# A change to a kernel

A Trainium2 kernel in raw Bass. Each change is traced through the code before it is run; then its result is given, and at the end why.

## The inputs

From the reference program:

~~~python
kernel_name = 'mk_decoder_preln_d4_seqx_r8_3357f6'
~~~

The reference program's inputs, by name, type and shape:

~~~text
x: float32 [8, 128, 128]
ctx_1024: float32 [8, 128, 128]
mask_BxSxS2_bf0: bool [8, 128, 128]
L0_attn_Wq: float32 [128, 1024]
L0_attn_Wkv: float32 [128, 64]
L0_attn_null_kv: float32 [64]
L0_attn_Wout: float32 [1024, 128]
L0_xattn_Wk: float32 [128, 128]
L0_xattn_bk: float32 [128]
L0_xattn_Wq: float32 [128, 128]
L0_xattn_bq: float32 [128]
L0_xattn_Wv: float32 [128, 128]
L0_xattn_bv: float32 [128]
L0_xattn_W1: float32 [128, 512]
L0_xattn_b1: float32 [512]
L0_xattn_W2: float32 [512, 128]
L0_xattn_b2: float32 [128]
L0_ffn_w_gate: float32 [512, 128]
L0_ffn_w_up: float32 [512, 128]
L0_ffn_w_down: float32 [128, 512]
L1_attn_in_proj_w: float32 [644, 128]
L1_attn_conv_w: float32 [384, 4]
L1_attn_conv_b: float32 [384]
L1_attn_init_states: float32 [4, 64, 64]
L1_attn_dt_bias: float32 [4]
L1_attn_A_log: float32 [4]
L1_attn_D: float32 [4]
L1_attn_norm_w: float32 [256]
L1_attn_out_proj_w: float32 [128, 256]
L1_xattn_wq_w: float32 [128, 128]
L1_xattn_wq_b: float32 [128]
L1_xattn_wk_w: float32 [128, 128]
L1_xattn_wk_b: float32 [128]
L1_xattn_wv_w: float32 [128, 128]
L1_xattn_wv_b: float32 [128]
L1_xattn_wo_w: float32 [128, 128]
L1_xattn_wo_b: float32 [128]
L1_ffn_router_scale: float32 [128]
L1_ffn_router_w: float32 [128, 8]
L1_ffn_gating_w: float32 [8, 2, 256, 128]
L1_ffn_linear_w: float32 [8, 256, 128]
L1_ffn_per_expert_scale: float32 [8]
L2_attn_Wq: float32 [128, 768]
L2_attn_Wk: float32 [128, 768]
L2_attn_Wv: float32 [128, 1536]
L2_attn_Wg: float32 [128, 1536]
L2_attn_Wo: float32 [1536, 128]
L2_attn_conv_q: float32 [768, 4]
L2_attn_conv_k: float32 [768, 4]
L2_attn_conv_v: float32 [1536, 4]
L2_attn_Wgk: float32 [128, 12]
L2_attn_Wb: float32 [128, 12]
L2_attn_b_b: float32 [12]
L2_attn_A_log: float32 [12]
L2_attn_dt_bias: float32 [12]
L2_attn_g_norm_weight: float32 [128]
L2_xattn_w_q: float32 [128, 128]
L2_xattn_b_q: float32 [128]
L2_xattn_w_k: float32 [128, 128]
L2_xattn_b_k: float32 [128]
L2_xattn_w_v: float32 [128, 128]
L2_xattn_b_v: float32 [128]
L2_xattn_w_o: float32 [128, 128]
L2_xattn_b_o: float32 [128]
L2_ffn_router_w: float32 [64, 128]
L2_ffn_correction_bias: float32 [64]
L2_ffn_up_w: float32 [64, 128, 64]
L2_ffn_down_w: float32 [64, 64, 128]
L2_ffn_shared_up_w: float32 [128, 256]
L2_ffn_shared_down_w: float32 [256, 128]
L3_attn_w_r: float32 [128, 128]
L3_attn_w_k: float32 [128, 128]
L3_attn_w_v: float32 [128, 128]
L3_attn_w_g: float32 [128, 128]
L3_attn_w_o: float32 [128, 128]
L3_attn_time_maa_k: float32 [128]
L3_attn_time_maa_v: float32 [128]
L3_attn_time_maa_r: float32 [128]
L3_attn_time_maa_g: float32 [128]
L3_attn_time_decay: float32 [16]
L3_attn_time_faaaa: float32 [16]
L3_attn_ln_g: float32 [128]
L3_attn_ln_b: float32 [128]
L3_xattn_Wq: float32 [128, 128]
L3_xattn_Wk: float32 [128, 128]
L3_xattn_Wv: float32 [128, 128]
L3_xattn_Wo: float32 [128, 128]
L3_ffn_W1: float32 [8, 128, 512]
L3_ffn_b1: float32 [8, 512]
L3_ffn_W2: float32 [8, 512, 128]
L3_ffn_b2: float32 [8, 128]
L3_ffn_Wr: float32 [128, 8]
L3_ffn_br: float32 [8]
~~~

## The kernel

This version passes the check below. Parts that the changes do not touch are left out, as marked.

~~~python
import numpy as np
import concourse.bass as bass
from concourse import mybir
F32 = mybir.dt.float32
BF16 = mybir.dt.bfloat16
U8 = mybir.dt.uint8
ALU = mybir.AluOpType
ACT = mybir.ActivationFunctionType
X = mybir.AxisListType.X
B, T, D = 8, 128, 128
H, HD = 16, 8
TOK = B * T
HALF = 512
# ... lines 14 to 21 left out
def pipeline(engine, step, per, lag, units=None):
# ... lines 23 to 43 left out
    def sb(self, name, shape, dtype=F32):
        return self.nc.alloc_sbuf_tensor(f"{self.name}_{name}", shape, dtype)
# ... lines 46 to 51 left out
        at, rows, cols = self.places[name]
# ... lines 53 to 55 left out
def bc(ap, axis, n):
    a = ap.unsqueeze(axis)
    shape = list(a.shape)
    shape[axis] = n
    return a.to_broadcast(shape)
def rows_of(ap, n):
    return ap.rearrange("p (a b) -> p a b", a=n)
# ... lines 63 to 91 left out
def begin(nc, g, loads):
    with nc.Block() as block:
# ... lines 94 to 99 left out
            def _(dve):
                dve.wait_ge(g.const.loaded, 16)
                nc.vector.tensor_copy(g.ident_bf[:], g.ident)
                for i in range(4):
                    part = slice(32 * i, 32 * i + 32)
                    nc.vector.tensor_copy(g.corner_bf[part, :], g.ident[part, part])
# ... lines 106 to 111 stand in the diff
class Norm:
    def __init__(self, nc, g, st, ahead=False, name="norm_"):
        self.nc, self.g = nc, g
        name = "ahead_" if ahead else name
        (self.var_ready, self.rstd_ready, self.h_ready, self.turned, self.hT_kept) = (
            st.sem(name + s) for s in ("var_ready", "rstd_ready", "h_ready", "turned", "hT_kept"))
# ... lines 118 to 126 left out
    def take_moments(self, dve, half, eps=1e-5):
# ... lines 128 to 136 left out
        b = slice(4 * half, 4 * half + 4)
        nc.vector.tensor_scalar(self.var[:, b], self.moments[:, b, 1], eps, None, ALU.add).then_inc(self.var_ready, 1)
    def invert(self, pool, half):
        if half < self.rooted:
            return
        b = slice(4 * half, 4 * half + 4)
        pool.wait_ge(self.var_ready, half + 1 - self.rooted)
        self.nc.gpsimd.tensor_tensor(self.rstd[:, b], self.var[:, b], self.power[:, b], ALU.pow).then_inc(self.rstd_ready, 1)
    def scale(self, dve, half):
# ... lines 146 to 150 left out
        for n in range(4 * half, 4 * half + 4):
            nc.vector.tensor_scalar(g.h[:, n, :], g.x[:, n, :], self.moments[:, n, 0:1], self.rstd[:, n:n + 1],
                                    ALU.subtract, ALU.mult).then_inc(self.h_ready, 1)
    def turn(self, pe, half, bank):
        if half < self.kept:
            return
        for j in range(4):
            if half >= self.scaled:
                pe.wait_ge(self.h_ready, 4 * (half - self.scaled) + j + 1)
            last = self.nc.tensor.transpose(bank[:, j * T:(j + 1) * T], self.g.h[:, 4 * half + j, :], self.g.ident)
        last.then_inc(self.turned, 1)
    def await_turned(self, engine, half):
        if half >= self.kept:
            engine.wait_ge(self.turned, half + 1 - self.kept)
    def keep(self, act, half, bank):
# ... lines 166 to 168 left out
        self.nc.scalar.activation(self.g.hT[:, half * HALF:(half + 1) * HALF], bank[:], ACT.Copy).then_inc(self.hT_kept, 1)
# ... lines 170 to 172 left out
def multi_query_attention(nc, g, w, st):
    NH, DH, Q = 16, 64, 4
    UNITS = B * NH // Q
    SCALE = DH ** -0.5
    W = T + 2
    norm, ahead = Norm(nc, g, st), Norm(nc, g, st, ahead=True)
    qT, kvT, kv = st.sb("qT", [128, NH // 2, TOK]), st.sb("kvT", [128, B, W]), st.sb("kv", [T, B, DH])
    causal, null_wide = st.sb("causal", [T, W], BF16), st.sb("null_wide", [128, T])
    top, shift, sums, inv = (st.sb(s, [T, 4, Q]) for s in ("top", "shift", "sums", "inv"))
    p, pT, oT = st.sb("p", [T, 4, Q, W]), st.sb("pT", [T, 3, Q * T]), st.sb("oT", [128, 4, 2 * T])
    (made, kept_act, kept_dve, null_ready, null_done, scored, shifted, exped, inverted, normed, turned, pT_kept_act,
     pT_kept_dve, mixed, oT_kept, projected, added) = (
        st.sem(s) for s in ("made", "kept_act", "kept_dve", "null_ready", "null_done", "scored", "shifted", "exped",
                            "inverted", "normed", "turned", "pT_kept_act", "pT_kept_dve", "mixed", "oT_kept",
                            "projected", "added"))
    bank = g.bank
# ... lines 189 to 208 left out
    def queries(i):
        j, half = (Q0.index(i), 0) if i in Q0 else (Q1.index(i), 1)
        return qT[:, j, half * HALF:(half + 1) * HALF]
# ... lines 212 to 216 left out
    with nc.Block() as block:
# ... lines 218 to 240 left out
        def _(pe):
            def make(i, lhsT, half):
                if i >= 4:
                    await_kept(pe, i - 4)
                nc.tensor.matmul(part(i)[:], lhsT, g.hT[:, half * HALF:(half + 1) * HALF], start=True, stop=True).then_inc(made, 1)
# ... lines 246 to 255 left out
            def scores(s):
# ... lines 257 to 267 left out
                if s >= 3:
                    pe.wait_ge(exped, s - 2)
                for a in range(2):
                    nc.tensor.matmul(bank[k + a][:, 0:2 * W], g.ident_bf[:], bc(causal[:], 1, 2), start=True, stop=False,
                                     skip_group_check=True)
                for j in range(2):
                    for a in range(2):
                        last = nc.tensor.matmul(bank[k + a][:, j * W:(j + 1) * W],
                                                qT[64 * a:64 * a + 64, 2 * q + j, n * T:(n + 1) * T],
                                                kvT[64 * a:64 * a + 64, n, :], start=False, stop=True,
                                                skip_group_check=True)
                last.then_inc(scored, 1)
            def turn(m):
# ... lines 281 to 285 left out
                last.then_inc(turned, 1)
            def mix(m):
# ... lines 288 to 295 left out
                last.then_inc(mixed, 1)
            def project(h):
                if h in LAST_OUT:
                    pe.wait_ge(oT_kept, 2 * h + 2)
                    pe.wait_ge(exped, (30, 32, 32)[h - 13])
# ... lines 301 to 336 left out
            def turn_context(half):
                if half == 0:
                    pe.wait_ge(g.ctx_loaded, 16)
                    pe.wait_ge(exped, 31)
# ... lines 341 to 343 left out
            for s in range(2, UNITS + 6):
# ... lines 345 to 352 left out
                if s == 32:
                    pe.wait_ge(exped, 30)
# ... lines 355 to 364 left out
        def _(act):
            def keep_hT(half):
                act.wait_ge(norm.turned, half + 1)
                nc.scalar.activation(g.hT[:, half * HALF:(half + 1) * HALF], part(3 * half)[:], ACT.Copy).then_inc(kept_act, 1)
# ... lines 369 to 371 left out
            def weigh(s):
                act.wait_ge(shifted, s + 1)
                if s >= 4:
                    act.wait_ge(turned, s - 3)
                k = 2 * (s % 3)
                for a in range(2):
                    for j in range(2):
                        i = 2 * a + j
                        last = nc.scalar.activation(p[:, s % 4, i, 0:T + 1], bank[k + a][:, j * W:j * W + T + 1], ACT.Exp,
                                                    bias=shift[:, s % 4, i:i + 1], scale=SCALE,
                                                    accum_out=sums[:, s % 4, i:i + 1])
                last.then_inc(exped, 1)
            def keep_turned(m):
                act.wait_ge(turned, m + 1)
                if m >= 3:
                    act.wait_ge(mixed, m - 2)
# ... lines 388 to 407 left out
            for half in range(2):
                act.wait_ge(ctx_turned, half + 1)
                nc.scalar.activation(g.ctxT[:, half * HALF:(half + 1) * HALF], bank[half][:], ACT.Copy)
        @block.vector
        def _(dve):
            def keep_keys(i, half):
                dve.wait_ge(made, MADE.index(i) + 1)
                nc.vector.tensor_copy(keys(half), rows_of(part(i)[:], 4)).then_inc(kept_dve, 1)
# ... lines 416 to 418 left out
            def keep_values(i, half):
                dve.wait_ge(made, MADE.index(i) + 1)
                nc.vector.tensor_tensor(kv[:, 4 * half:4 * half + 4, :], rows_of(part(i)[:, 0:4 * DH], 4),
                                        bc(w["null_row"][:, 0:DH], 1, 4), ALU.subtract).then_inc(kept_dve, 1)
            def find_shift(s):
                dve.wait_ge(scored, s + 1)
                nc.vector.tensor_reduce(top[:, s % 4, :].rearrange("p (a j) -> p a j", a=2), both_banks(s), X, ALU.max)
                dve.drain()
                nc.vector.tensor_scalar(shift[:, s % 4, :], top[:, s % 4, :], -SCALE, None, ALU.mult).then_inc(shifted, 1)
            def invert(m):
                dve.wait_ge(exped, m + 1)
                nc.vector.reciprocal(inv[:, m % 4, :], sums[:, m % 4, :]).then_inc(inverted, 1)
            def keep_turned(m):
                dve.wait_ge(turned, m + 1)
                if m >= 3:
                    dve.wait_ge(mixed, m - 2)
                nc.vector.tensor_copy(pT[:, m % 3, :], tps[:]).then_inc(pT_kept_dve, 1)
            def keep_mixed(m):
                dve.wait_ge(mixed, m + 1)
# ... lines 438 to 467 left out
            for s in range(2, UNITS + 6):
# ... lines 469 to 481 left out
                if s == 29:
                    dve.wait_ge(norm.turned, 2)
                    ahead.scale(dve, 0)
    g.norm_scaled, g.norm_kept = 1, 1
def small_head_attention(nc, g, w, st, scale, keys_from, shared_mask=None, per_sequence=False, out_weight=None):
    LAST = B + 4
    G = 4
    split = Norm.is_kept(g)
    FIRST = HALF // 2 if split else HALF
    carries = out_weight is not None
# ... lines 492 to 510 stand in the diff
    k_bank_too = bank[3]
    masked = per_sequence or shared_mask is not None
    if per_sequence:
        places = st.sb("places", [128, 4, T], BF16)
    elif masked:
# ... lines 516 to 518 left out
    mix, o_bank, top_bank = bank[0], bank[1][:, 0:T], bank[3][:, 0:T]
    turned_bank, out_bank = bank[4], bank[5][:, 0:D]
    hT_bank, q_bank, k_bank, v_bank = (bank[0], bank[4]), (bank[2], bank[7]), (bank[1], bank[6]), (bank[7], bank[5])
    keys_here = keys_from is g.hT
    last_bias = "bo" in w.places and out_weight is not None
    def half_of(t, half):
        return t[:, half * HALF:(half + 1) * HALF]
    with nc.Block() as block:
# ... lines 527 to 530 left out
        def _(pool):
            def scale_mask(n):
                nc.gpsimd.tensor_scalar(g.mask_parts[:, n, :, :], g.mask8[:, n, :, :], NEG, None, ALU.mult).then_inc(mask_ready, 1)
            if per_sequence:
                nc.gpsimd.memset(places[:], 0.0)
                pool.drain()
                for m in range(4):
# ... lines 538 to 547 stand in the diff
                scale_mask(0)
                scale_mask(1)
            for b in range(4):
                nc.gpsimd.memset(values[:, b, :, :], 0.0)
            pool.drain()
            nc.gpsimd.memset(counters[:, 0:32, :], 1.0).then_inc(cleared, 1)
            for b in range(4, B):
                nc.gpsimd.memset(values[:, b, :, :], 0.0)
            pool.drain()
            nc.gpsimd.memset(counters[:, 32:64, :], 1.0).then_inc(cleared, 1)
            if per_sequence:
# ... lines 559 to 566 stand in the diff
            if per_sequence:
                for n in range(5, B):
                    scale_mask(n)
            if carries:
                ahead.invert(pool, 0)
        @block.tensor
        def _(pe):
            def make_first_keys():
                nc.tensor.matmul(k_bank[0][:, 0:FIRST], w["wk"], keys_from[:, 0:FIRST], start=True, stop=True).then_inc(k_made, 1)
                if split:
                    nc.tensor.matmul(k_bank_too[:, 0:HALF - FIRST], w["wk"], keys_from[:, FIRST:HALF],
                                     start=True, stop=True).then_inc(k_made_too, 1)
            def make_more_keys():
                nc.tensor.matmul(k_bank[1][:], w["wk"], half_of(keys_from, 1), start=True, stop=True).then_inc(k_made, 1)
            def make_values(half):
                nc.tensor.matmul(v_bank[half][:], g.ident, bc(w["bv"], 1, 4), start=True, stop=False, skip_group_check=True)
                for j in range(4):
                    b = 4 * half + j
                    last = nc.tensor.matmul(v_bank[half][:, j * D:(j + 1) * D], g.ctxT[:, b * T:(b + 1) * T], w["wv"],
                                            start=False, stop=True, skip_group_check=True)
                last.then_inc(v_made, 1)
            def make_queries(half):
                norm.await_kept(pe, half)
                if half == 1:
                    pe.wait_ge(v_kept, 1)
                nc.tensor.matmul(q_bank[half][:], w["wq"], half_of(g.hT, half), start=True, stop=True).then_inc(q_made, 1)
            def turn_shared_mask():
                nc.tensor.matmul(mask_banks[0][:, 0:T], shared_mask, g.ident_bf[:], start=True, stop=True).then_inc(mask_made, 1)
                pe.wait_ge(copies_ready, 1)
# ... lines 596 to 598 left out
                last.then_inc(mask_made, 1)
            def repeat_turned_mask():
                pe.wait_ge(mask_kept, 1)
                for m in range(4):
                    last = nc.tensor.matmul(mask_banks[2][:, m * T:(m + 1) * T], copies[:, m, :, :].rearrange("p i q -> p (i q)"),
                                            mask_turned[:], start=True, stop=True)
                last.then_inc(mask_made, 1)
# ... lines 606 to 619 stand in the diff
                    pe.wait_ge(oT_kept, n - 3)
                if per_sequence:
                    if n == 0:
                        pe.wait_ge(places_ready, 1)
                    pe.wait_ge(mask_ready, n + 1)
                    for m in range(4):
                        for i in range(G):
                            rows = slice(32 * i, 32 * i + 32)
                            nc.tensor.matmul(score[i][:], places[rows, m, :], bc(g.mask_parts[rows, n, m, :], 1, 4),
                                             start=(m == 0), stop=False, skip_group_check=True)
                elif masked:
                    if n == 0:
                        pe.wait_ge(mask_kept, 3)
                    for m in range(4):
                        for i in range(G):
                            rows = slice(32 * i, 32 * i + 32)
                            nc.tensor.matmul(rows_of(score[i][:], 4)[:, :, 32 * m:32 * m + 32], by_key[rows, m, :],
# ... lines 637 to 650 stand in the diff
                if n >= 2:
                    pe.wait_ge(normed, n - 1)
                if n >= 4 and out_weight is not None:
                    pe.wait_ge(added, n - 3)
                if masked:
                    for m in range(4):
                        for i in range(G):
                            rows = slice(32 * i, 32 * i + 32)
                            part = g.mask_parts[rows, n, m, :] if per_sequence else by_query[rows, m, :]
                            nc.tensor.matmul(rows_of(flip[i][:], 4)[:, :, 32 * m:32 * m + 32], part,
                                             bc(g.corner_bf[rows, :], 1, 4), start=(m == 0), stop=False, skip_group_check=True)
                for r in range(4):
# ... lines 663 to 677 stand in the diff
                    pe.wait_ge(topped, G * (n + 2) + 1)
                for R in range(2):
                    for s in range(2):
                        for j in range(4):
                            h = 8 * R + 2 * j + s
                            last = nc.tensor.matmul(mix[32 * j:32 * j + 32, R * T:(R + 1) * T], values[:, n, h, :],
                                                    pT[:, n % 2, h, :], start=(s == 0), stop=(s == 1))
                last.then_inc(mixed, 1)
            def turn_out(n):
                pe.wait_ge(normed, n + 1)
                if n + 3 < B:
                    pe.wait_ge(topped, G * (n + 3) + 2)
                if n >= 1:
                    pe.wait_ge(oT_kept, n)
                nc.tensor.transpose(o_bank, o[:].rearrange("p m s d -> p (m s d)"), g.ident).then_inc(o_turned, 1)
            def turn_top(n):
                pe.wait_ge(topped, G * (n + 1))
                nc.tensor.transpose(top_bank, top[:], g.ident).then_inc(top_turned, 1)
            def project(n):
                pe.wait_ge(oT_kept, n + 1)
                if n + 3 < B:
                    pe.wait_ge(exped, G * (n + 3) + 2)
# ... lines 700 to 702 left out
            def turn_mixed(n):
                pe.wait_ge(raw_kept, n + 1)
                if n + 1 < B:
                    pe.wait_ge(exped, G * (n + 1) + 1)
                if n >= 1:
                    pe.wait_ge(normed, n)
                for R in range(2):
                    last = nc.tensor.transpose(turned_bank[:, R * T:(R + 1) * T], raw[:, R, :], g.ident)
                last.then_inc(turned, 1)
# ... lines 712 to 728 left out
            if shared_mask is not None:
                pe.wait_ge(mask_kept, 3)
# ... lines 731 to 740 left out
            for k in range(1, LAST):
# ... lines 742 to 753 left out
                if carries and k == B + 1:
                    ahead.turn(pe, 0, score[2])
# ... lines 756 to 758 left out
        def _(act):
            def keep_keys():
                act.wait_ge(shift_ready, 1)
                act.wait_ge(k_made, 1)
                for r in range(4):
                    nc.scalar.activation(ks[:, r, 0:FIRST], k_bank[0][:, 0:FIRST], ACT.Identity, bias=shift[:, r:r + 1],
# ... lines 765 to 771 stand in the diff
            def keep_values(half):
                act.wait_ge(cleared, half + 1)
                act.wait_ge(v_made, half + 1)
                nc.scalar.activation(slots[:, 32 * half:32 * half + 32], v_bank[half][:].rearrange("p (m s d) -> p m s d", s=2, d=HD),
                                     ACT.Copy).then_inc(v_kept, 1)
            def weigh(n, banks):
                if n >= 2:
                    act.wait_ge(mixed, n - 1)
                for i in banks:
                    act.wait_ge(flipped, G * n + i + 1)
                    nc.scalar.activation(pT[:, n % 2, 4 * i:4 * i + 4, :], rows_of(flip[i][:], 4), ACT.Exp,
                                         scale=scale).then_inc(exped, 1)
# ... lines 784 to 786 left out
            def keep_raw(n):
                act.wait_ge(mixed, n + 1)
                nc.scalar.activation(raw[:], rows_of(mix[:, 0:2 * T], 2), ACT.Copy).then_inc(raw_kept, 1)
# ... lines 790 to 806 left out
            for k in range(1, LAST):
# ... lines 808 to 815 left out
                if carries and k == B + 2:
                    ahead.keep(act, 0, score[2])
        @block.vector
        def _(dve):
            def keep_shared_mask():
                nc.vector.tensor_copy(copies[:], bc(g.ident_bf[:].rearrange("p (m q) -> p m q", m=4), 2, 4)).then_inc(copies_ready, 1)
                for m, (out, cols) in enumerate(((mask_turned[:], T), (by_query[:].rearrange("p m k -> p (m k)"), HALF),
                                                 (by_key[:].rearrange("p m k -> p (m k)"), HALF))):
                    dve.wait_ge(mask_made, m + 1)
                    nc.vector.tensor_copy(out, mask_banks[m][:, 0:cols]).then_inc(mask_kept, 1)
            def keep_keys():
                dve.wait_ge(shift_ready, 1)
                dve.wait_ge(k_made_too, 1)
                for r in range(4):
                    nc.vector.tensor_scalar(ks[:, r, FIRST:HALF], k_bank_too[:, 0:HALF - FIRST], g.in_group[:, r:r + 1], shift[:, r:r + 1],
                                            ALU.mult, ALU.add).then_inc(k_kept_by_dve, 1)
            def find_top(n):
                if n >= 1:
# ... lines 834 to 844 stand in the diff
                nc.vector.reciprocal(inv[:], heads[:, :, 2 * HD:2 * HD + 2])
                dve.drain()
                nc.vector.tensor_tensor(o[:], heads[:, :, 0:2 * HD].rearrange("p m (s d) -> p m s d", s=2),
                                        bc(inv[:], 3, HD), ALU.mult).then_inc(normed, 1)
            def add(n):
                if n == 0 and last_bias:
                    dve.wait_ge(biased, 1)
                dve.wait_ge(projected, n + 1)
                nc.vector.tensor_tensor(g.x[:, n, :], g.x[:, n, :], out_bank, ALU.add).then_inc(added, 1)
            if shared_mask is not None:
                keep_shared_mask()
            if split:
                keep_keys()
            norm.take_moments(dve, 0)
# ... lines 859 to 864 stand in the diff
                    dve.drain()
                    ahead.take_moments(dve, 0)
                if carries and k == 9:
                    norm.await_turned(dve, 1)
                    ahead.scale(dve, 0)
# ... lines 870 to 875 stand in the diff
                    normalise(k - 2)
    if carries:
        g.norm_scaled, g.norm_kept = 1, 1
    return oT, ks
def cross_attention(nc, g, w, st):
    small_head_attention(nc, g, w, st, HD ** -0.5, g.ctxT, out_weight=w["wo"])
def masked_cross_attention(nc, g, w, st):
    small_head_attention(nc, g, w, st, HD ** -0.5, g.ctxT, per_sequence=True, out_weight=w["wo"])
def attention_with_mlp(nc, g, w, st):
    NJ = 4
    bank = g.bank
# ... lines 887 to 889 left out
    ternary, rows = TernaryWeights(nc, g, st), QuantisedRows(nc, g, st)
    with nc.Block() as block:
# ... lines 892 to 895 left out
        def _(pe):
            def raise_to(m):
# ... lines 898 to 900 left out
                nc.tensor.matmul(bank[m % 6][:], w["w1"][:, j * 128:(j + 1) * 128],
                                 oT[:, half * HALF:(half + 1) * HALF], start=True, stop=True).then_inc(up, 1)
# ... lines 903 to 924 left out
        def _(act):
            for m in range(2 * NJ):
                j, half = m % NJ, m // NJ
                act.wait_ge(up, m + 1)
                nc.scalar.activation(hid[:, j, half * HALF:(half + 1) * HALF], bank[m % 6][:], ACT.Gelu,
                                     bias=w["b1"][:, j:j + 1]).then_inc(kept, 1)
        @block.vector
        def _(dve):
            def add(half):
                b = slice(4 * half, 4 * half + 4)
                dve.wait_ge(down, half + 1)
                nc.vector.tensor_tensor(g.x[:, b, :], g.x[:, b, :], rows_of(bank[6 + half][:], 4), ALU.add)
# ... lines 937 to 951 left out
class TernaryWeights:
    def __init__(self, nc, g, st):
        self.nc, self.g, self.w = nc, g, g.packs["L0_ffn"]
        self.rowsum, self.unit_inv = st.sb("rowsum", [128, 3]), st.sb("unit_inv", [128, 3])
        self.wf = st.sb("wf", [128, 3, HALF])
        self.summed, self.means, self.unit_ready = (st.sem(s) for s in ("rows_summed", "means", "unit_ready"))
    def sum_rows(self, dve):
        nc, w, rowsum = self.nc, self.w, self.rowsum
        dve.wait_ge(w.loaded, 16)
        for j, name in enumerate(("gate", "up", "down")):
            nc.vector.tensor_reduce(rowsum[:, j:j + 1], w[name], X, ALU.add, apply_absolute_value=True)
        dve.drain()
        nc.vector.tensor_scalar(rowsum[:], rowsum[:], 1.0 / (HALF * D), None, ALU.mult).then_inc(self.summed, 1)
# ... lines 965 to 967 left out
    def round_weights(self, dve, bank):
# ... lines 969 to 977 left out
        nc.vector.tensor_scalar(wf[:], wf[:], ROUND, ROUND, ALU.add, ALU.subtract)
# ... lines 979 to 1007 left out
class SoftmaxRouter:
    E = 8
    def __init__(self, nc, g, w, st):
        self.nc, self.g, self.w = nc, g, w
        E = self.E
# ... lines 1013 to 1015 left out
        self.made, self.centered, self.exped, self.routed, self.combine_turned, self.combT_kept, self.biases = (
            st.sem(s) for s in ("made", "centered", "exped", "routed", "combine_turned", "combT_kept", "biases"))
# ... lines 1018 to 1039 left out
    def scalar(self, act):
        act.wait_ge(self.centered, 1)
        self.nc.scalar.activation(self.logit[:], self.logit[:], ACT.Exp).then_inc(self.exped, 1)
    def keep_weights(self, act):
        act.wait_ge(self.combine_turned, 1)
        for half in range(2):
# ... lines 1046 to 1048 left out
    def vector(self, dve):
# ... lines 1050 to 1059 left out
        nc.vector.tensor_tensor(logit[:], logit[:], best[:, :, 0:1].to_broadcast([T, B, E]),
                                ALU.subtract).then_inc(self.centered, 1)
        dve.wait_ge(self.exped, 1)
# ... lines 1063 to 1071 left out
        for half in range(2):
            b = slice(4 * half, 4 * half + 4)
            self.nc.vector.tensor_tensor(self.g.x[:, b, :], self.g.x[:, b, :], rows_of(self.g.bank[6 + half][:], 4), ALU.add)
class RenormedRouter:
    E = 8
    def __init__(self, nc, g, w, st):
        self.nc, self.g, self.w = nc, g, w
        E = self.E
# ... lines 1080 to 1084 left out
        self.power_set, self.squared, self.rms_ready, self.router_ready, self.made, self.centered, self.exped = (
            st.sem(s) for s in ("power_set", "squared", "rms_ready", "router_ready", "made", "centered", "exped"))
# ... lines 1087 to 1099 left out
    def scalar(self, act):
        act.wait_ge(self.centered, 1)
        self.nc.scalar.activation(self.logit[:], self.logit[:], ACT.Exp).then_inc(self.exped, 1)
# ... lines 1103 to 1113 left out
    def vector(self, dve):
# ... lines 1115 to 1125 left out
        nc.vector.tensor_tensor(logit[:], logit[:], best[:, :, 0:1].to_broadcast([T, B, E]),
                                ALU.subtract).then_inc(self.centered, 1)
        dve.wait_ge(self.exped, 1)
# ... lines 1129 to 1141 left out
class GroupedRouter:
    E, G, SCALE = 64, 8, 2.5
    def __init__(self, nc, g, w, st):
        self.nc, self.g, self.w = nc, g, w
        E, G = self.E, self.G
        self.combine = st.sb("combine", [T, B, E])
        self.score, self.biased, self.chosen, self.rest = (st.sb(s, [T, B, E]) for s in ("score", "biased", "chosen", "rest"))
# ... lines 1149 to 1169 left out
    def score_groups(self, dve, half):
        nc, G = self.nc, self.G
        score, biased, chosen, rest = (self.of(t, half) for t in (self.score, self.biased, self.chosen, self.rest))
# ... lines 1173 to 1188 left out
        nc, G = self.nc, self.G
# ... lines 1190 to 1205 left out
    def choose_experts(self, dve, half):
        nc = self.nc
        biased, rest, best = (self.of(t, half) for t in (self.biased, self.rest, self.best))
# ... lines 1209 to 1214 left out
    def weigh_experts(self, dve, half):
        nc = self.nc
        score, chosen, rest, combine = (self.of(t, half) for t in (self.score, self.chosen, self.rest, self.combine))
# ... lines 1218 to 1231 left out
def many_experts(nc, g, w, st):
    SHARED, TILES, AHEAD, BATCH, RING = 2, 32, 20, 4, 3
# ... lines 1234 to 1236 left out
    bank = g.bank
# ... lines 1238 to 1243 left out
        st.sem(s) for s in ("hidden", "relued", "squared", "weighed", "summed", "y_kept", "y_turned", "share_turned",
                            "share_kept", "share_written"))
# ... lines 1246 to 1248 left out
        half, j = k // PER_HALF, k % PER_HALF
        return half, j < SHARED, (TILES + j if j < SHARED else j - SHARED)
    def weighed_before(k):
        half, j = k // PER_HALF, k % PER_HALF
# ... lines 1253 to 1400 left out
def gated_experts(nc, g, w, st):
    E, TILES = 8, 2
    norm, route = Norm(nc, g, st), RenormedRouter(nc, g, w, st)
    bank = g.bank
# ... lines 1405 to 1498 left out
def wide_experts(nc, g, w, st):
    E, TILES = 8, 4
    norm, route = Norm(nc, g, st), SoftmaxRouter(nc, g, w, st)
    bank = g.bank
    rows, shift = g.bias_rows, st.sb("shift", [128, E * TILES])
    aT = st.sb("aT", [128, 2, TILES, HALF])
    rows_turned, shift_kept, hidden, activated, summed, added = (
        st.sem(s) for s in ("rows_turned", "shift_kept", "hidden", "activated", "summed", "added"))
# ... lines 1507 to 1510 left out
    with nc.Block() as block:
# ... lines 1512 to 1516 left out
        def _(pe):
# ... lines 1518 to 1538 left out
            nc.tensor.transpose(bank[6][:, 0:E * TILES], rows, g.ident[0:E * TILES, 0:E * TILES]).then_inc(rows_turned, 1)
# ... lines 1540 to 1554 left out
        def _(act):
            act.wait_ge(rows_turned, 1)
            nc.scalar.activation(shift[:], bank[6][:, 0:E * TILES], ACT.Copy).then_inc(shift_kept, 1)
# ... lines 1558 to 1560 left out
            for m in range(UNITS):
# ... lines 1562 to 1566 left out
                for j in range(TILES):
                    act.wait_ge(hidden, TILES * m + j + 1)
                    nc.scalar.activation(aT[:, u, j, :], up[j][:], ACT.Gelu,
                                         bias=shift[:, TILES * ex + j:TILES * ex + j + 1]).then_inc(activated, 1)
# ... lines 1571 to 1594 left out
def ternary_ffn(nc, g, w, st):
    INNER, PAIRS = HALF, B // 2
    bank, wq, unit = g.bank, g.ternary_wq, g.ternary_unit
    norm, ahead = Norm(nc, g, st), Norm(nc, g, st, ahead=True)
    rows = QuantisedRows(nc, g, st)
# ... lines 1600 to 1605 left out
        st.sem(s) for s in ("h_turned", "hqT_kept", "hidden", "silu_ready", "prod_ready", "inverted", "scaled",
                            "rounded", "prod_turned", "prodT_kept", "made", "added"))
    gate, up, tps, out = bank[0:2], bank[2:4], g.bank_bf[4:6], bank[6:8]
    with nc.Block() as block:
# ... lines 1610 to 1665 left out
        def _(act):
            def keep_rows(half):
                act.wait_ge(h_turned, half + 1)
                nc.scalar.activation(hqT[:, half * HALF:(half + 1) * HALF], tps[half][:, 0:HALF], ACT.Copy).then_inc(hqT_kept, 1)
# ... lines 1670 to 1684 left out
            def keep_products(q):
                for u in range(2):
# ... lines 1687 to 1689 left out
                    nc.scalar.activation(prodT[:, u, :, :], rows_of(tps[u][:, 0:HALF], 4), ACT.Copy).then_inc(prodT_kept, 1)
# ... lines 1691 to 1701 left out
        def _(dve):
# ... lines 1703 to 1718 left out
            def round_products(q):
# ... lines 1720 to 1722 left out
                nc.vector.tensor_scalar(prodq[:], prodf[:], ROUND, ROUND, ALU.add, ALU.subtract).then_inc(rounded, 1)
# ... lines 1724 to 1753 left out
def time_mix(nc, g, w, st):
    bank = g.bank
# ... lines 1756 to 1759 left out
    own, earlier = st.sb("own", [D, 4, D]), st.sb("earlier", [D, 4, D])
    kT, gateT = st.sb("kT", [D, TOK]), st.sb("gateT", [D, TOK])
# ... lines 1762 to 1777 left out
    R, K, V, G = range(4)
    turn_bank, r_bank, k_bank, v_bank, g_bank = bank[0:2], (bank[2], bank[7]), (bank[3], bank[6]), (bank[4], bank[7]), bank[6:8]
    score, y_bank, c_bank, small_bank, last_bank = bank[0:4], bank[4], bank[5], bank[6], (bank[7], *bank[0:3])
# ... lines 1781 to 2128 left out
def state_space(nc, g, w, st):
    norm, ahead = Norm(nc, g, st), Norm(nc, g, st, ahead=True)
    NH, DH, DS, TAPS = 4, 64, 64, 4
    DI = NH * DH
    UNITS = 8
    bank = g.bank
    rows = (128, 128, DS, DS)
# ... lines 2136 to 2153 left out
    mixed, seg, ysum, yps, out = bank[0:2], bank[2:4], bank[4:6], bank[6], bank[7]
# ... lines 2155 to 2163 left out
    with nc.Block() as block:
# ... lines 2165 to 2197 left out
        def _(pe):
# ... lines 2199 to 2231 left out
            def sum_pairs(n):
# ... lines 2233 to 2241 left out
                for j in range(2):
                    nc.tensor.matmul(ysum[u][:, DI + j * 128:DI + (j + 1) * 128], c[:, j, n, :], skip[:, j, :], start=True, stop=False,
                                     skip_group_check=True)
# ... lines 2245 to 2294 left out
        def _(act):
# ... lines 2296 to 2300 left out
            def silu(m):
                j, b = unit(m)
                act.wait_ge(convolved, m + 1)
                nc.scalar.activation(c[0:rows[j], j, b, :], c[0:rows[j], j, b, :], ACT.Silu,
                                     bias=w["conv_b"][0:rows[j], j:j + 1]).then_inc(silu_done, 1)
# ... lines 2306 to 2440 left out
def delta_rule(nc, g, w, st):
    norm, ahead = Norm(nc, g, st), Norm(nc, g, st, ahead=True)
    NH, DK, DV, TAPS, G, NB = 12, 64, 128, 4, 4, 32
# ... lines 2444 to 2446 left out
    bank, banks = g.bank, g.banks
    TILES = [M for M in range(8 * GROUPS) if M < 8 or M % 8 < 4]
# ... lines 2449 to 2541 left out
    with nc.Block() as block:
# ... lines 2543 to 2598 left out
                last = nc.gpsimd.tensor_copy(pick[:, i, 2 * i:2 * i + 2], g.const["half"])
# ... lines 2600 to 2875 left out
        def _(act):
# ... lines 2877 to 2951 left out
            def keep_carry(k):
# ... lines 2953 to 2956 left out
                nc.scalar.activation(carried[64:128, k % 2, :, :], rows_of(bank_carry[64:128, 0:256], G), ACT.Copy).then_inc(carry_kept, 1)
            def keep_far(k):
                act.wait_ge(far_made, k + 1)
                nc.scalar.activation(AT[0:64, k % B, :, 64:128], rows_of(bank_carry[0:64, 0:256], G), ACT.Copy).then_inc(far_kept, 1)
# ... lines 2961 to 3047 left out
        def _(dve):
# ... lines 3049 to 3158 left out
            def keep_low(hg, half):
                dve.wait_ge(low_made, 2 * hg + half + 1)
                after(dve, carry_made, B * hg)
                nc.vector.tensor_copy(half_inverse[BLOCKS[1], 4 * half:4 * half + 4, :, 0:NB].rearrange("p b h s -> p (b h) s"),
                                      rows_of(bank_join[half][BLOCKS[1], :], 16)).then_inc(low_kept, 1)
# ... lines 3164 to 3287 left out
def build(nc, dram, out, layouts, first=0, last=12):
    g = Net()
    g.dram = dram
    g.banks = nc.alloc_psum_tensor("banks", [128, 8, HALF], F32)
    g.bank = [g.banks[:, n, :] for n in range(8)]
    g.bank_bf = [t[:].bitcast(BF16) for t in g.bank]
    sb = nc.alloc_sbuf_tensor
    g.x, g.h = sb("x", [T, B, D], F32), sb("h", [T, B, D], F32)
    g.hT, g.ctxT = sb("hT", [D, TOK], F32), sb("ctxT", [D, TOK], F32)
# ... lines 3297 to 3302 stand in the diff
        sb(f"norm_{n}", [T, B], F32) for n in ("var", "rstd", "power")]
    x_loaded, stored = nc.alloc_semaphore("x_loaded"), nc.alloc_semaphore("stored")
    g.x_loaded = x_loaded
    g.norm_rooted, g.norm_scaled, g.norm_kept = 0, 0, 0
    g.ternary_wq, g.ternary_unit = sb("ternary_wq", [128, 3, HALF], BF16), sb("ternary_unit", [128, 3], F32)
    g.region_a = sb("region_a", [128, max(layouts[n][1] for n in ("L1_ffn", "L2_ffn"))], F32)
# ... lines 3309 to 3342 left out
    g.ident = g.const["ident"]
# ... lines 3344 to 3364 left out
def constants():
    r, c = np.arange(128)[:, None], np.arange(128)[None, :]
    f = np.float32
    return [
        ("ident", np.eye(128, dtype=f)),
        ("head", (r // HD == np.arange(H)[None, :]).astype(f)),
# ... lines 3371 to 3396 left out
def every_row(v, rows=128):
# ... lines 3398 to 3405 left out
def attention_pieces(weights, biases=None):
# ... lines 3407 to 3410 left out
    bq, bk, bv, bo = biases
    return pieces + [("bq", column(bq)), ("bk", column(bk)), ("bv", every_row(bv)), ("bo", every_row(bo))]
def state_space_pieces(i):
    w_in, conv_w, conv_b = i["L1_attn_in_proj_w"], i["L1_attn_conv_w"], i["L1_attn_conv_b"]
    parts = ((0, 128), (128, 256), (256, 320), (320, 384))
    taps, shift = np.zeros((128, 4, 4), np.float32), np.zeros((128, 4), np.float32)
# ... lines 3417 to 3490 left out
~~~

## The check

Each version is built for the chip and then run in the instruction-level simulator with its race detector on. The run must end, and the outputs must be finite and agree with the reference within bounds. A version can fail by a data race, a semaphore race, a deadlock, NaN or inf, wrong values, a read of memory that it has not written, or a refusal by the build. The simulator fills memory that was never written with NaN and refuses most reads of bytes that still belong to an earlier tile. The race detector takes semaphore waits and drains, with what follows from them, as order. Queue order serves between TensorE's matmuls and transposes, except in the row-tile case below; on another engine it does not order a compute instruction's write after an earlier compute instruction's read, whatever the distance. It also counts as data races, when nothing orders them, two engines on one PSUM bank and 32-partition quadrant, reads included; two matmuls from different row tiles of one tiling mode into one bank and quadrant; and two Pool instructions in which different Q7 cores both read or both write the same 16 partitions, the cores being counted from each operand's start partition. A wait on an engine's compute instruction covers its earlier compute instructions. Most reads of SBUF or PSUM bytes last written under another tensor's name are refused, padding included.

## Change 1, to the kernel above

~~~diff
--- before.py
+++ after.py
@@ -106,6 +106,9 @@
                 nc.vector.tensor_copy(g.causal_bf[:, 0, :], g.const["neg_causal"])
                 nc.vector.tensor_copy(g.shifted_bf[:, 0, :], g.const["neg_shifted"])
                 nc.vector.tensor_reduce(g.in_group[:], g.const["head"].rearrange("p (i r) -> p r i", r=4), X, ALU.add)
+                nc.vector.tensor_reduce(g.top_row[:], g.ident.rearrange("p (i c) -> p c i", c=32)[:, 24:28, :], X, ALU.add)
+                dve.drain()
+                nc.vector.tensor_reduce(g.not_last[:], g.in_group[:, 0:3], X, ALU.add)
             @block.gpsimd
             def _(pool):
                 nc.gpsimd.memset(g.norm_scratch[4][:], -0.5)
@@ -492,19 +495,19 @@
     norm = Norm(nc, g, st)
     ahead = Norm(nc, g, st, ahead=True) if carries else None
     ks, values = st.sb("ks", [128, 4, TOK]), st.sb("values", [T, B, H, 4 * HD])
-    shift, kT, minus = st.sb("shift", [128, 4]), st.sb("kT", [128, HALF]), st.sb("minus", [128, 4, T])
+    shift, kT, minus = st.sb("shift", [128, 4]), st.sb("kT", [128, HALF]), st.sb("minus", [128, T])
     slots = values[:].rearrange("p b (j s) (t d) -> p (b j) (s t) d", s=2, d=HD)[:, :, 0::5, :]
     counters = values[:].rearrange("p b (j s) d -> p (b j) (s d)", s=2)[:, :, 2 * HD::4 * HD + 1]
     qT, oT = st.sb("qT", [128, TOK]), st.sb("oT", [128, TOK])
-    top, topT = st.sb("top", [T, 128]), st.sb("topT", [128, T])
+    top, q_first, q_top = st.sb("top", [T, 128]), st.sb("q_first", [128, TOK]), st.sb("q_top", [128, T])
     pT, raw = st.sb("pT", [T, 2, H, T]), st.sb("raw", [128, 2, T])
     inv, o = st.sb("inv", [T, H // 2, 2]), st.sb("o", [T, H // 2, 2, HD])
-    (cleared, shift_ready, minus_ready, places_ready, mask_ready, copies_ready, mask_made, mask_kept, q_made, q_kept, k_made, k_made_too, k_kept, k_kept_by_dve, k_kept_too,
-     kT_kept, v_made, v_kept, biased, scored, topped, top_turned, topT_kept, flipped, exped, mixed, raw_kept, turned,
+    (cleared, shift_ready, minus_ready, places_ready, mask_ready, copies_ready, mask_made, mask_kept, q_made, q_kept, q_first_kept, k_made, k_made_too, k_kept, k_kept_by_dve, k_kept_too,
+     kT_kept, v_made, v_kept, biased, scored, topped, top_turned, q_topped, flipped, exped, mixed, raw_kept, turned,
      normed, o_turned, oT_kept, projected, added) = (
         st.sem(s) for s in ("cleared", "shift_ready", "minus_ready", "places_ready", "mask_ready", "copies_ready", "mask_made", "mask_kept", "q_made",
-                            "q_kept", "k_made", "k_made_too", "k_kept", "k_kept_by_dve", "k_kept_too", "kT_kept", "v_made", "v_kept", "biased", "scored",
-                            "topped", "top_turned", "topT_kept", "flipped", "exped", "mixed", "raw_kept", "turned",
+                            "q_kept", "q_first_kept", "k_made", "k_made_too", "k_kept", "k_kept_by_dve", "k_kept_too", "kT_kept", "v_made", "v_kept", "biased", "scored",
+                            "topped", "top_turned", "q_topped", "flipped", "exped", "mixed", "raw_kept", "turned",
                             "normed", "o_turned", "oT_kept", "projected", "added"))
     bank = g.bank
     score, flip = bank[0:4], bank[4:8]
@@ -538,10 +541,12 @@
                     last = nc.gpsimd.tensor_copy(places[:, m, 32 * m:32 * m + 32], g.corner_bf[:])
                 last.then_inc(places_ready, 1)
             pool.wait_ge(w.loaded, 16)
-            nc.gpsimd.tensor_tensor(shift[:], g.in_group[:], w["bk"].to_broadcast([128, 4]), ALU.mult).then_inc(shift_ready, 1)
+            nc.gpsimd.tensor_tensor(shift[:], g.in_group[:], w["bk"].to_broadcast([128, 4]), ALU.mult)
+            pool.drain()
+            nc.gpsimd.tensor_tensor(shift[:, 0:3], shift[:, 0:3], g.top_row[:, 0:3], ALU.subtract).then_inc(shift_ready, 1)
             norm.invert(pool, 0)
             nc.gpsimd.memset(top[:], 0.0)
-            nc.gpsimd.tensor_scalar(minus[:], bc(g.in_group[:], 2, T), -1.0, None, ALU.mult).then_inc(minus_ready, 1)
+            nc.gpsimd.tensor_scalar(minus[:], g.top_row[:, 3:4].to_broadcast([128, T]), -1.0, None, ALU.mult).then_inc(minus_ready, 1)
             norm.invert(pool, 1)
             if per_sequence:
                 pool.wait_ge(g.mask_loaded, 64)
@@ -559,8 +564,9 @@
                 for n in range(2, 5):
                     scale_mask(n)
             pool.wait_ge(kT_kept, 1)
-            nc.gpsimd.tensor_tensor(ks[:, :, HALF:TOK], bc(kT[:], 1, 4), bc(g.in_group[:], 2, HALF),
-                                    ALU.mult).then_inc(k_kept_too, 1)
+            for r in range(4):
+                nc.gpsimd.tensor_scalar(ks[:, r, HALF:TOK], kT[:], g.in_group[:, r:r + 1], shift[:, r:r + 1],
+                                        ALU.mult, ALU.add).then_inc(k_kept_too, 1)
             if last_bias:
                 pool.wait_ge(norm.h_ready, 4 * (2 - norm.scaled))
                 nc.gpsimd.tensor_tensor(g.x[:], g.x[:], bc(w["bo"], 1, B), ALU.add).then_inc(biased, 1)
@@ -606,14 +612,14 @@
             def scores(n):
                 if n == 0:
                     pe.wait_ge(q_kept, 1)
+                    pe.wait_ge(q_first_kept, 1)
                     pe.wait_ge(k_kept, 4)
                 if n == 0 and split:
                     pe.wait_ge(k_kept_by_dve, 4)
                 if n == 4:
-                    pe.wait_ge(q_kept, 2)
-                    pe.wait_ge(k_kept_too, 1)
+                    pe.wait_ge(k_kept_too, 4)
                 if n >= 1:
-                    pe.wait_ge(topT_kept, n)
+                    pe.wait_ge(q_topped, n)
                 if n >= 3:
                     pe.wait_ge(raw_kept, n - 2)
                 if n >= 4:
@@ -637,14 +643,19 @@
                                              bc(g.corner_bf[rows, :], 1, 4), start=(m == 0), stop=False, skip_group_check=True)
                 for i in range(G):
                     rows = slice(32 * i, 32 * i + 32)
-                    nc.tensor.matmul(score[i][:], qT[rows, n * T:(n + 1) * T], ks[rows, :, n * T:(n + 1) * T],
-                                     start=not masked, stop=True, skip_group_check=True).then_inc(scored, 1)
+                    nc.tensor.matmul(score[i][:, 0:3 * T], q_first[rows, n * T:(n + 1) * T], ks[rows, 0:3, n * T:(n + 1) * T],
+                                     start=not masked, stop=False, skip_group_check=True)
+                for i in range(G):
+                    rows = slice(32 * i, 32 * i + 32)
+                    nc.tensor.matmul(score[i][:, 3 * T:4 * T], qT[rows, n * T:(n + 1) * T], ks[rows, 3, n * T:(n + 1) * T],
+                                     start=False, stop=True, skip_group_check=True).then_inc(scored, 1)
             def flip_scores(n):
-                pe.wait_ge(topT_kept, n + 1)
+                pe.wait_ge(q_topped, n + 1)
                 if n == 0:
                     pe.wait_ge(v_kept, 2)
                     pe.wait_ge(kT_kept, 1)
                     pe.wait_ge(q_kept, 2)
+                    pe.wait_ge(q_first_kept, 2)
                     pe.wait_ge(minus_ready, 1)
                 if n >= 1:
                     pe.wait_ge(exped, G * n)
@@ -663,15 +674,12 @@
                     for i in range(G):
                         rows = slice(32 * i, 32 * i + 32)
                         nc.tensor.matmul(flip[i][:, r * T:(r + 1) * T], ks[rows, r, n * T:(n + 1) * T],
-                                         qT[rows, n * T:(n + 1) * T], start=(not masked and r == 0), stop=False,
-                                         skip_group_check=True)
-                for r in range(4):
-                    for i in range(G):
-                        rows = slice(32 * i, 32 * i + 32)
-                        last = nc.tensor.matmul(flip[i][:, r * T:(r + 1) * T], minus[rows, r, :], topT[rows, :],
-                                                start=False, stop=True, skip_group_check=True)
-                        if r == 3:
-                            last.then_inc(flipped, 1)
+                                         q_top[rows, :] if r < 3 else qT[rows, n * T:(n + 1) * T],
+                                         start=(not masked and r == 0), stop=False, skip_group_check=True)
+                for i in range(G):
+                    rows = slice(32 * i, 32 * i + 32)
+                    nc.tensor.matmul(flip[i][:, 3 * T:4 * T], minus[rows, :], q_top[rows, :],
+                                     start=False, stop=True, skip_group_check=True).then_inc(flipped, 1)
             def mix_values(n):
                 pe.wait_ge(exped, G * (n + 1))
                 if n + 2 < B:
@@ -765,7 +773,7 @@
                                          scale=g.in_group[:, r:r + 1]).then_inc(k_kept, 1)
             def keep_more_keys():
                 act.wait_ge(k_made, 2)
-                nc.scalar.activation(kT[:], k_bank[1][:], ACT.Identity, bias=w["bk"]).then_inc(kT_kept, 1)
+                nc.scalar.activation(kT[:], k_bank[1][:], ACT.Copy).then_inc(kT_kept, 1)
             def keep_queries(half):
                 act.wait_ge(q_made, half + 1)
                 nc.scalar.activation(half_of(qT, half), q_bank[half][:], ACT.Identity, bias=w["bq"]).then_inc(q_kept, 1)
@@ -834,11 +842,16 @@
                     dve.wait_ge(top_turned, n)
                 for i in range(G):
                     dve.wait_ge(scored, G * n + i + 1)
-                    nc.vector.tensor_reduce(top[:, 32 * i:32 * i + 32:HD], rows_of(score[i][:], 4), X,
+                    nc.vector.tensor_reduce(top[:, 32 * i + 24:32 * i + 28], rows_of(score[i][:], 4), X,
                                             ALU.max).then_inc(topped, 1)
             def keep_top(n):
                 dve.wait_ge(top_turned, n + 1)
-                nc.vector.tensor_copy(topT[:], top_bank).then_inc(topT_kept, 1)
+                dve.wait_ge(q_first_kept, n // 4 + 1)
+                nc.vector.tensor_tensor(q_top[:], q_first[:, n * T:(n + 1) * T], top_bank, ALU.add).then_inc(q_topped, 1)
+            def keep_first_queries(half):
+                dve.wait_ge(q_made, half + 1)
+                nc.vector.tensor_scalar(half_of(q_first, half), q_bank[half][:], w["bq"], g.not_last[:],
+                                        ALU.add, ALU.mult).then_inc(q_first_kept, 1)
             def normalise(n):
                 dve.wait_ge(turned, n + 1)
                 heads = rows_of(turned_bank[:, 0:2 * T], H // 2)
@@ -859,6 +872,7 @@
             norm.take_moments(dve, 1)
             norm.scale(dve, 0)
             norm.scale(dve, 1)
+            keep_first_queries(0)
             dve.wait_ge(minus_ready, 1)
             for k in range(LAST):
                 if carries and k == 8:
@@ -870,6 +884,8 @@
                 if k < B:
                     find_top(k)
                     keep_top(k)
+                if k == 0:
+                    keep_first_queries(1)
                 if 0 <= k - 4 < B and out_weight is not None:
                     add(k - 4)
                 if 0 <= k - 2 < B:
@@ -3297,6 +3313,7 @@
     g.ident_bf = sb("ident_bf", [T, T], BF16)
     g.causal_bf, g.shifted_bf = sb("causal_bf", [T, 1, T], BF16), sb("shifted_bf", [T, 1, T], BF16)
     g.in_group, g.corner_bf = sb("in_group", [128, 4], F32), sb("corner_bf", [128, 32], BF16)
+    g.top_row, g.not_last = sb("top_row", [128, 4], F32), sb("not_last", [128, 1], F32)
     g.ctx_loaded = nc.alloc_semaphore("ctx_loaded")
     g.mask_loaded, g.bias_loaded = nc.alloc_semaphore("mask_loaded"), nc.alloc_semaphore("bias_loaded")
     g.norm_scratch = [sb("norm_stats", [T, B, 6], F32), sb("norm_moments", [T, B, 2], F32)] + [
~~~

### Trace

1. The hunks, in order.
- `begin`: two DVE reduces write new `g.top_row` [128,4] and `g.not_last` [128,1], a drain between them.
- Allocations: `minus` becomes [128,T]; `topT` gives way to `q_first` [128,TOK] and `q_top` [128,T]; new semaphores `q_first_kept`, `q_topped`.
- Pool: `shift[:, 0:3]` loses `top_row[:, 0:3]`; `minus` is built from `top_row[:, 3:4]`.
- Pool: `ks[:, r, HALF:TOK]` in four instructions, `k_kept_too` counts to 4.
- PE `scores`: waits changed, `q_kept >= 2` at n == 4 dropped; matmul split into columns 0:384 (`q_first`) and 384:512 (`qT`), banks 0 to 3.
- PE `flip_scores`: new waits; `q_top` as moving operand; one `minus` matmul per bank 4 to 7.
- ACT `keep_more_keys`: bias dropped.
- DVE: `top` columns move to 32i+24..27; `keep_top` writes `q_top`; new `keep_first_queries` reads `q_bank[half]`, called before the loop (half 0) and at k == 0 (half 1).
- `build`: two allocations.

2. New constants. `top_row[p, c]` sums `ident[p, 32i + 24 + c]` over i, so it is 1 where p % 32 == 24 + c. `head[p, h]` is `p // 8 == h`; with h = 4i + r, `in_group[p, r]` is 1 where (p // 8) % 4 == r. `not_last` is therefore 1 for p % 32 < 24 and 0 for rows 24 to 31 of each quadrant. Does `not_last` read `in_group` too early? The `dve.drain()` stands between the write and the read.

3. Arithmetic of the keys. For r < 3, `ks[p, r] = k * in_group + shift`, with `shift = in_group * bk - top_row`. Rows of head r hold k + bk, row 24 + r holds -1, the rest 0. For r == 3, rows 24 to 31 hold k + bk. The second half now takes `kT` without bias and adds `shift`, which contains `bk`: the bias is applied once. The Pool read-modify-write of `shift` follows `pool.drain()`.

4. Arithmetic of the scores. `q_first = (q + bq) * not_last` is 0 in rows 24 to 31, so the -1 entries contribute nothing in `scores` for r < 3; r == 3 uses `qT` unchanged. `top[:, 32i+24+r]` is the maximum of head 4i + r, other columns 0 from the memset. After the transpose `q_top = q_first + top_bank` holds q in rows 0 to 23 and the maxima in rows 24 to 27. Flip for r < 3 gives k·q - top_r. For r == 3, `minus` is -1 on row 27 only, and `q_top` row 27 is top_3. The values agree with the earlier version.

5. Accumulation flags. Unmasked `scores`: the first matmul has `start=True` on columns 0:384; the second has `start=False` on 384:512. The Trainium skill, page "PSUM — Partial Sum Buffer", states that a first matmul clears the written-bits over the whole bank and that a later matmul without the flag overwrites where the bit is clear. Columns 384:512 are overwritten, as needed. Masked: the mask matmuls have set all bits, and both parts add. In `flip`, unmasked, r == 0 starts the bank and r = 1..3 overwrite; masked, r = 0..3 all add onto the mask; in both, `minus` adds on columns 384:512. Each row tile i keeps its own bank.

6. Semaphore counts. `scored` still rises 4 per n, on the second group, and a wait on it covers the earlier matmul of the same bank. `flipped` rises 4 per n, to 32 at n = 7. `k_kept_too` reaches 4 and is waited at 4. `q_topped` reaches n + 1 after `keep_top(n)`, as `topT_kept` did. The dropped `q_kept >= 2` at n == 4 remains in `flip_scores(0)`; the PE loop that orders it before `scores(4)` is left out.

7. `keep_top` waits `q_first_kept >= n // 4 + 1`: 1 for n = 0..3, 2 for n = 4..7. `keep_first_queries(0)` precedes the loop and `keep_first_queries(1)` is issued at k == 0, so both increments lie earlier on the DVE queue. Can `keep_first_queries(1)` block? It waits `q_made >= 2`; `flip_scores(0)` already needed `q_kept >= 2`, so the second queries precede it on PE. No cycle is visible in the printed lines.

8. Does `keep_top(n + 1)` overwrite `q_top` while `flip_scores(n)` reads it? It waits `top_turned >= n + 2`, a PE increment, which covers `flip_scores(n)` if that is issued before `turn_top(n + 1)`. The loop is left out; nothing is concluded.

9. The new PSUM reader. `q_bank = (bank[2], bank[7])`. PE writes `q_bank[0]` and increments `q_made` to 1. ACT:
`act.wait_ge(q_made, half + 1)` then `activation(half_of(qT, half), q_bank[half][:], ...)`, incrementing `q_kept`.
DVE:
`dve.wait_ge(q_made, half + 1)` then `tensor_scalar(half_of(q_first, half), q_bank[half][:], ...)`, incrementing `q_first_kept`.
Both read all 128 partitions and 512 columns of bank 2 for half 0.

10. Does anything order these two reads? `keep_first_queries` has one wait, on a PE semaphore. `keep_queries` has one wait, the same. DVE's earlier waits before `keep_first_queries(0)` are on `mask_made`, `shift_ready`, `k_made_too` and the norm's semaphores; the norm work produces `g.h`, from which the queries are made, so it comes before `q_made` and cannot follow `keep_queries(0)`. In the other direction `q_first_kept` is new, and the diff adds waits on it only in `scores`, `flip_scores` and `keep_top`; no ACT line waits on it. The next DVE increment after the read is `topped`, which follows `scored`, which needs `q_kept >= 1`, so ACT cannot be waiting on it ahead of `keep_queries(0)`. Both engines are released by the same increment, with no order between them.

11. The same skill page states that a ScalarE read paired with a VectorE read on one bank and quadrant raises the collision error and returns wrong data, and the check counts two engines on one bank and quadrant as a data race, reads included. Bank 2 meets that in all four quadrants, in the first call of `small_head_attention`.

12. Half 1, bank 7. DVE reads after `keep_top(0)`, which follows `scores(0)` and so `q_kept >= 1` only; `q_kept >= 2` is waited by PE in `flip_scores(0)`, after `q_topped >= 1`. Unless the unseen PE order supplies a link, this pair is unordered too. The later overwrite of bank 7 as `flip[3]` is closed by `pe.wait_ge(q_first_kept, 2)`, and of bank 2 as `score[2]` by `pe.wait_ge(q_first_kept, 1)`.

13. Operands and space. `keep_top` has one PSUM input; `keep_first_queries` has one PSUM tensor and two fp32 pointer scalars. Pool operands are all SBUF, starting at partition 0. SBUF change per call and partition: +4096 for `q_first`, -1536 for `minus`, `q_top` equal to `topT`: +2560 bytes. The total cannot be formed from the printed lines.

14. Weighing. Values, flags and counts hold. A space refusal would come first but nothing printed points to it. The unordered ACT and DVE reads of bank 2 are present on every schedule, since no wait links them, and come before the possible repeat on bank 7. The forecast is a data race, a PSUM bank conflict on `q_bank[0]`.

Verdict before the run: it fails with a data race (chance of passing: 4 in 100).

### Result

The version failed with a data race.

~~~text
PsumBankConflict: PSUM bank conflict (core 0): DVE READ(banks) and the earlier Activation READ(banks) both use PSUM bank 2, partitions 0-31, and nothing orders them: the earlier instruction is Activation instruction #158 and engine DVE is only synchronized with Activation instructions through #157.
Prior Instruction I-2496 : ACT Activation wait:S[L0_xattn_q_made]>=1 out=[dt.float32@L0_xattn_qT_set:[[1024, 128], [1, 512]]] in=[dt.float32@banks_set+1024:[[4096, 128], [1, 512]], dt.float32@region_b_set+3651:[[12432, 128], [1, 1]], 1, 0] func=ActivationFunctionType.Identity  update:S[L0_xattn_q_kept]++1
Current Instruction I-2655 : DVE TensorScalarPtr wait:S[L0_xattn_q_made]>=1 out=[dt.float32@L0_xattn_q_first_set:[[1024, 128], [1, 512]]] in=[dt.float32@banks_set+1024:[[4096, 128], [1, 512]], dt.float32@region_b_set+3651:[[12432, 128], [1, 1]], dt.float32@not_last_set:[[1, 128], [1, 1]]] op0=AluOpType.add reverse0=False op1=AluOpType.mult reverse1=False apply_transpose=False is_tensor_scalar_addr=False is_scalar_tensor_tensor=False is_tensor_tensor_scan=False negate_second_output=False  update:S[L0_xattn_q_first_kept]++1
~~~

## Trying a fix

Step 10 found it: Activation #158 (I-2496) is `keep_queries(0)` and the DVE instruction I-2655 is `keep_first_queries(0)`, both released by `q_made` >= 1 on bank 2. A wait on `q_kept` orders this pair and step 12's pair on bank 7.

~~~diff
--- before.py
+++ after.py
@@ -850,5 +850,5 @@
                 nc.vector.tensor_tensor(q_top[:], q_first[:, n * T:(n + 1) * T], top_bank, ALU.add).then_inc(q_topped, 1)
             def keep_first_queries(half):
-                dve.wait_ge(q_made, half + 1)
+                dve.wait_ge(q_kept, half + 1)
                 nc.vector.tensor_scalar(half_of(q_first, half), q_bank[half][:], w["bq"], g.not_last[:],
                                         ALU.add, ALU.mult).then_inc(q_first_kept, 1)
~~~

ACT increments `q_kept` after its own read, which itself follows `q_made`, so the DVE read now comes after both the matmul and the ACT read, in each half. No new cycle is visible: `scores(0)` already needs `q_kept` 1 and `flip_scores(0)` already needs 2. No count or space changes. The remaining risk is a second fault in the left-out loop order, such as the reuse of `q_top`, though that follows the pattern of the former `topT`. Chance of passing: 87 in 100.

The patched version passed the check.

The pass confirms that ordering the DVE reads after ACT's removes the conflict and that the added wait causes no deadlock; the patched version was not run on a chip. It is a cure: both reads remain, in a fixed order. It gives up any overlap of the two. For half 0, a wait in `keep_queries` on `q_first_kept` would also order them; that was not run, and whether it could deadlock rests on ACT lines that are left out. Whether half 1 needed the wait was not tested alone.

## Why change 1 failed

Two engines may not use one PSUM bank and quadrant unordered, reads against reads included. The message and the Trainium skill, page "PSUM — Partial Sum Buffer", agree on this. In the passing kernel ACT was the sole printed reader of the queries in that bank, so the producer's semaphore was enough.

A chip would be harmed wherever the two reads overlap in time: that page reports the collision error and mostly wrong data for such readers (not run for this kernel).

The trace in hindsight. Steps 9 to 11 decided it. One reason in step 10 is too wide: `make_queries(0)` reads only `half_of(g.hT, 0)`, so `norm.scale(dve, 1)`, which precedes `keep_first_queries(0)` on DVE, need not come before `q_made` reaches 1. The conclusion of that step stands, and the message confirms the missing order although the step leaned partly on left-out norm lines. The +2560 bytes of step 13 recount as 4096 − 1536, and the build accepted the space. Steps 6 and 8 left the PE loop order open; the patched version keeps those lines, and its pass settles step 8 for the checker only. For step 6 the repair adds an order of its own, since `keep_first_queries(1)` now waits for `q_kept` to reach 2 before the later `q_topped` increments that `scores(4)` needs. Step 12's possible second fault, on bank 7, rested on the unseen PE order and was never reached by the failing run; in the patched version the wait on `q_kept` orders that pair as well.

To carry over. When a change adds a second engine as reader of a matmul result, check whether both readers use the same quadrant of that PSUM bank with nothing but the producer's semaphore to order them. A shared wait orders each after the matmul, not one after the other, and two reads also collide.
